# A change to a kernel

A Trainium2 kernel in raw Bass. Each change is traced through the code before it is run; then its result is given, and at the end why.

## The inputs

From the reference program:

~~~python
kernel_name = 'mk_gnn_preln_d1_gnn_r64_70a215'
_drawn_inputs = setup_inputs
def setup_inputs(seed: int=0):
    np.random.seed(seed)
    _w = jnp.asarray
    def _rec_inputs():
        import jax
        import jax.numpy as jnp
        _gk = jax.random.key(seed)
        x = -0.000202 + 1 * jax.random.normal(jax.random.fold_in(_gk, 1), (100000, 64), jnp.float32)
        _s = jax.random.randint(jax.random.fold_in(_gk, 2), (25000,), 0, 100000, jnp.int32)
        _d = jax.random.randint(jax.random.fold_in(_gk, 3), (25000,), 0, 100000, jnp.int32)
        _loop = jnp.arange(100000, dtype=jnp.int32)
        src = jnp.concatenate([_s, _d, _loop])
        dst = jnp.concatenate([_d, _s, _loop])
        _o = jnp.argsort(dst, stable=True)
        src = src[_o]
        dst = dst[_o]
        return (x, src, dst)
    x, src, dst = _rec_inputs()
    def _L0_gnn_setup():
        import jax, jax.numpy as jnp
        import numpy as np
        N = 100000
        D = 64
        H = 128
        E = 25000
        key = jax.random.key(seed)
        k_nodes, k_edges, k_w1, k_w2 = jax.random.split(key, 4)
        nodes = jax.random.normal(k_nodes, (N, D), dtype=jnp.float32)
        edges = jax.random.randint(k_edges, (E, 2), 0, N, dtype=jnp.int32)
        W1 = jax.random.normal(k_w1, (2 * D, H), dtype=jnp.float32) * (1.0 / np.sqrt(2 * D))
        b1 = jnp.zeros((H,), dtype=jnp.float32)
        W2 = jax.random.normal(k_w2, (H, D), dtype=jnp.float32) * (1.0 / np.sqrt(H))
        b2 = jnp.zeros((D,), dtype=jnp.float32)
        return {'nodes': nodes, 'edges': edges, 'W1': W1, 'b1': b1, 'W2': W2, 'b2': b2}
    _L0_gnn_all = _L0_gnn_setup()
    _L0_gnn_in = {k: v for k, v in _L0_gnn_all.items() if k in ('W1', 'b1', 'W2', 'b2')}
    del _L0_gnn_all
    return {'x': x, 'src': src, 'dst': dst, 'L0_gnn_W1': _L0_gnn_in['W1'], 'L0_gnn_b1': _L0_gnn_in['b1'], 'L0_gnn_W2': _L0_gnn_in['W2'], 'L0_gnn_b2': _L0_gnn_in['b2']}
def setup_inputs(seed=0):
    import zlib
    import numpy as np
    out = dict(_drawn_inputs(seed))
    spreads = {'L0_gnn_b1': (0.0, 0.1), 'L0_gnn_b2': (0.0, 0.1)}
    factors = {}
    for name, (base, spread) in spreads.items():
        noise = np.random.default_rng([zlib.crc32(name.encode()), seed]).standard_normal(out[name].shape)
        drawn = base * np.exp(spread * noise) if base else spread * noise
        out[name] = jnp.asarray(drawn.astype(out[name].dtype))
    for name, factor in factors.items():
        out[name] = (out[name] * factor).astype(out[name].dtype)
    return out
~~~

## The kernel

This version passes the check below. Parts that the changes do not touch are left out, as marked.

~~~python
from contextlib import ExitStack
import concourse.bass as bass
from concourse import mybir
F32 = mybir.dt.float32
BF16 = mybir.dt.bfloat16
I32 = mybir.dt.int32
ALU = mybir.AluOpType
ACT = mybir.ActivationFunctionType
AX = mybir.AxisListType
P = 128
BANK = 512
ENDS = 2
TILES = 2
SLOTS = TILES * ENDS
PER_ROUND = 2
PARTS = 3
EPS = 1e-5
FAR = 1 << 23
def gnn_layer(
    nc: bass.Bass,
    x: bass.AP,
    src: bass.AP,
# ... lines 23 to 28 left out
):
    N, D = x.shape
    E = src.shape[0]
    H = W1.shape[1]
    assert H == P and 2 * D == P
    ROUND = PER_ROUND * TILES
    COLS = -(-E // P)
    COLS += -COLS % ROUND
    LAST = E - (P - 1) * COLS
    assert 1 < LAST <= COLS
    BITS = COLS.bit_length()
    assert N << BITS < 1 << 31
    BLOCKS = -(-(COLS + 4 * TILES) * ENDS // P)
    WIDE = BLOCKS * P // ENDS
    R = 8
    CHUNK = P * R
    NCH = -(-N // CHUNK)
    NCH += NCH % 2
    OVER = NCH * CHUNK - N
    assert 0 <= OVER <= CHUNK
    LEAST = NCH + 2
    MOST = COLS // ROUND
    assert LEAST < MOST
    FILL = 25
    NF = N // (P * FILL)
    REST = N - NF * P * FILL
    REST_P = 32
    REST_R = REST // REST_P
    assert REST_P * REST_R == REST and REST_R <= FILL
    FC = 2
    FB = 3
    STEPS = (NCH - FC) // FC
    assert STEPS % FB == 0 and NCH % FC == 0
    acc = nc.dram_tensor("accumulator", [N + ENDS * P, D], F32).ap()
    dense = nc.dram_tensor("dense", [NCH * CHUNK, D], F32).ap()
    tile_rows = nc.dram_tensor("tile_rows", [WIDE * ENDS, P], F32).ap()
    with ExitStack() as ctx:
        def sb(name, shape, dt=F32):
            return ctx.enter_context(nc.sbuf_tensor(name, shape, dt))
        def sem(name):
            return ctx.enter_context(nc.semaphore(name))
        ident = sb("ident", [P, P])
        ones = sb("ones", [P, P])
        before = sb("before", [P, P], BF16)
        spare = sb("spare", [P, SLOTS])
        column = sb("column", [P, COLS])
# ... lines 75 to 91 left out
        edges = sb("edges", [P, WIDE, ENDS])
        turned_list = sb("turned_list", [P, BLOCKS, P])
        counts = sb("counts", [P, 2])
        kept = sb("kept", [P, 1])
        flags = sb("flags", [P, 4])
        zeros = sb("zeros", [P, ENDS, D])
        b2_fill = sb("b2_fill", [P, FILL, D])
        rounds_f = sb("rounds_f", [1, 2])
        rounds_i = sb("rounds_i", [1, 2], I32)
        g_idx = [sb(f"g_idx{u}", [P, SLOTS], I32) for u in range(2)]
        s_idx = [sb(f"s_idx{u}", [P, SLOTS], I32) for u in range(2)]
        rows = [sb(f"rows{u}", [P, SLOTS, D]) for u in range(2)]
        upd = [sb(f"upd{u}", [P, SLOTS, D]) for u in range(2)]
        ends = [sb(f"ends{u}", [P, SLOTS, P]) for u in range(2)]
        same = [sb(f"same{u}", [P, SLOTS, P], BF16) for u in range(2)]
        seen = [sb(f"seen{u}", [P, TILES, 3, P], BF16) for u in range(2)]
        dup = sb("dup", [P, SLOTS])
        away = sb("away", [P, SLOTS])
        e_sum = sb("e_sum", [P, SLOTS])
# ... lines 111 to 132 left out
        n_out = sb("n_out", [P, R, D])
        fs = [sb(f"fs{b}", [P, FC, R, D]) for b in range(FB)]
        fn = [sb(f"fn{b}", [P, FC, R, D]) for b in range(FB)]
        bank = [ctx.enter_context(nc.psum_tensor(f"bank{b}", [P, BANK], F32)) for b in range(8)]
        E_TURN, E_HID, E_MSG, E_UPD, N_TURN, N_HID, N_MSG = bank[0], bank[1], bank[2], bank[3], bank[4], bank[5:7], bank[7]
        padded = sem("padded")
        lists_in = sem("lists_in")
        weights_in = sem("weights_in")
        consts = sem("consts")
        zeroed = sem("zeroed")
        sums = sem("sums")
        setup = sem("setup")
        list_turned = sem("list_turned")
        list_copied = sem("list_copied")
        list_stored = sem("list_stored")
        filled = sem("filled")
        rounds_set = sem("rounds_set")
        root_table = sem("root_table")
        g_idx_set = sem("g_idx_set")
        gathered = [sem(f"gathered{u}") for u in range(2)]
        added = [sem(f"added_{n}") for n in ("src", "dst")]
        pool_steps = sem("pool_steps")
        scattered = sem("scattered")
        all_scattered = sem("all_scattered")
        ends_in = [sem(f"ends_in{u}") for u in range(2)]
# ... lines 158 to 169 left out
        e_turned = sem("e_turned")
        e_hT_set = sem("e_hT_set")
# ... lines 172 to 193 left out
        n_msg_made = sem("n_msg_made")
        n_out_set = sem("n_out_set")
        n_stored = sem("n_stored")
        n_out_free = sem("n_out_free")
        f_in = [sem(f"f_in{b}") for b in range(FB)]
        f_stored = [sem(f"f_stored{b}") for b in range(FB)]
        f_out_set = sem("f_out_set")
        COUNTED = 7
        FILL_MADE = COUNTED + 5
        KEPT = FILL_MADE + 4
        LISTED = KEPT + 3 + 4 * BITS + 7
        SETUP_DONE = LISTED + 3 + 1
        N_FILLS = NF + 1
        ALL_WEIGHTS = 16 * 6
        ALL_CONSTS = 6
        GROUPS = [list(range(b, min(b + 4, BLOCKS))) for b in range(0, BLOCKS, 4)]
        assert len(GROUPS) <= 6
        block = ctx.enter_context(nc.Block())
        def flat(a):
            return a.rearrange("p s d -> p (s d)")
        def each(a):
            return a.unsqueeze(2).to_broadcast([a.shape[0], a.shape[1], D])
        def columns(k, first):
            return flat(edges[:, bass.ds(k * ROUND + first, TILES), :])
        def by_tile(a):
            return a[:].rearrange("p (t e) q -> p t e q", e=ENDS)
        def by_tile_column(k, first):
            return edges[:, bass.ds(k * ROUND + first, TILES), :]
        def by_end(a, end):
            return a[:].rearrange("p (t e) -> p t e", e=ENDS)[:, :, end]
        def more_rounds(engine):
            engine.wait_ge(rounds_set, 1)
            return engine.value_load(rounds_i[0:1, 0:1], min_val=0, max_val=MOST - LEAST)
        @block.sync
        def _(sp):
            sp.wait_ge(padded, 3)
            for raw, first in ((s_raw, src), (d_raw, dst)):
                for lo, hi in ((0, 112), (112, P - 1)):
                    sp.dma_start(raw[lo:hi, :], first[lo * COLS:hi * COLS].rearrange("(p n) -> p n", n=COLS)
                                 ).then_inc(lists_in, 16)
                sp.dma_start(raw[P - 1:P, 0:LAST], first[(P - 1) * COLS:E][None, :]).then_inc(lists_in, 16)
            for lo, hi in ((0, 112), (112, P - 1)):
                sp.dma_start(d_next[lo:hi, :], dst[lo * COLS + 1:hi * COLS + 1].rearrange("(p n) -> p n", n=COLS)
                             ).then_inc(lists_in, 16)
            sp.dma_start(d_next[P - 1:P, 0:LAST - 1], dst[(P - 1) * COLS + 1:E][None, :]).then_inc(lists_in, 16)
            sp.wait_ge(setup, FILL_MADE)
            for c in range(NF):
                sp.dma_start(acc[c * P * FILL:(c + 1) * P * FILL, :].rearrange("(p r) d -> p r d", p=P),
                             b2_fill[:]).then_inc(filled, 16)
            sp.dma_start(acc[NF * P * FILL:N, :].rearrange("(p r) d -> p r d", p=REST_P),
                         b2_fill[0:REST_P, 0:REST_R]).then_inc(filled, 16)
            def load_ends(u, first_row):
                sp.dma_start(flat(ends[u][:]),
                             tile_rows[bass.ds(first_row, SLOTS), :].rearrange("s q -> (s q)").partition_broadcast(P)
                             ).then_inc(ends_in[u], 16)
            def load_x(first):
                sp.dma_start(nx[:], x[bass.ds(first, CHUNK), :].rearrange("(p r) d -> p r d", p=P)).then_inc(n_in, 16)
            def sp_round(k, load, old):
                for u in range(2):
                    sp.wait_ge(same_set, k * 2 + (u + 1))
                    load_ends(u, k * (ROUND * ENDS) + (u + 2) * SLOTS)
                if load:
                    sp.wait_ge(n_xh_set, k + 1)
                    load_x(k * CHUNK + (CHUNK - OVER))
                if old:
                    sp.wait_ge(n_out_set, k)
                    sp.dma_start(dense[bass.ds(k * CHUNK - CHUNK, CHUNK), :].rearrange("(p r) d -> p r d", p=P),
                                 n_out[:]).then_inc(n_stored, 16)
                    sp.wait_ge(n_stored, k * 16)
                    sp.sem_inc(n_out_free, 1)
            sp.sem_inc(n_out_free, 1)
            load_x(0)
            sp.wait_ge(list_stored, 16 * len(GROUPS))
            for u in range(2):
                load_ends(u, u * SLOTS)
            more = more_rounds(sp)
            sp_round(0, True, False)
            with sp.Fori(1, NCH - 1) as k:
                sp_round(k, True, True)
            sp_round(NCH - 1, False, True)
            sp_round(NCH, False, True)
            with sp.Fori(NCH + 1, more + LEAST) as k:
                sp_round(k, False, False)
            sp.wait_ge(all_scattered, 1)
            def load_step(b, first):
                for to, whence, at in ((fs, acc, first), (fn, dense, first + OVER)):
                    sp.dma_start(to[b][:], whence[bass.ds(at, FC * CHUNK), :].rearrange("(c p r) d -> p c r d", p=P, c=FC)
                                 ).then_inc(f_in[b], 16)
# ... lines 282 to 288 left out
            with sp.Fori(1, STEPS // FB) as k:
                for b in range(FB):
                    sp.wait_ge(f_stored[b], k * 16 + (16 if b == 0 else 0))
                    load_step(b, k * (FC * FB * CHUNK) + (FC * b * CHUNK - OVER))
            sp.wait_ge(f_stored[0], 16 * (STEPS // FB + 1))
            load_step(0, FC * STEPS * CHUNK - OVER)
        @block.gpsimd
        def _(pool):
            nc.gpsimd.memset(zeros[:], 0.0).then_inc(zeroed, 1)
            nc.gpsimd.memset(ones[:], 1.0).then_inc(consts, 1)
            nc.gpsimd.memset(eps[:], EPS).then_inc(consts, 1)
            pool.wait_ge(consts, 1)
            nc.gpsimd.affine_select(out=ident[:], in_=ones[:], compare_op=ALU.is_equal, fill=0.0, base=0,
                                    pattern=[[-1, P]], channel_multiplier=1).then_inc(consts, 1)
            nc.gpsimd.affine_select(out=before[:], in_=ones[:], compare_op=ALU.is_gt, fill=0.0, base=0,
                                    pattern=[[-1, P]], channel_multiplier=1).then_inc(consts, 1)
            nc.gpsimd.iota(column[:], [[1, COLS]], base=0, channel_multiplier=0,
                           allow_small_or_imprecise_dtypes=True).then_inc(consts, 1)
            nc.gpsimd.iota(spare[:], [[0, TILES], [P, ENDS]], base=N, channel_multiplier=1,
                           allow_small_or_imprecise_dtypes=True).then_inc(consts, 1)
            pool.wait_ge(zeroed, 1)
            for end in range(ENDS):
                pool.dma_start(acc[N + end * P:N + (end + 1) * P, :], zeros[:, end, :]).then_inc(added[end], 16)
            pool.sem_inc(scattered, 1)
            def gather(u, s):
                pool.indirect_dma_start(
                    out=rows[u][:, s, :], out_offset=None, in_=x[:, :],
                    in_offset=bass.IndirectOffsetOnAxis(ap=g_idx[u][:, s:s + 1], axis=0)).then_inc(gathered[u], 16)
            def scatter_tile(u, t, k):
                if t == 0:
                    pool.wait_ge(e_upd_set, k * 2 + (u + 1))
                    pool.wait_ge(s_idx_set, k * 2 + (u + 1))
                    pool.sem_inc(pool_steps, 1)
                done = k * (16 * ROUND) + 16 * (u * TILES + t + 1)
                for end in range(ENDS):
                    pool.wait_ge(added[end], done)
                pool.sem_inc(pool_steps, 1)
                for end in range(ENDS):
                    s = ENDS * t + end
                    pool.indirect_dma_start(
                        out=acc[:, :], out_offset=bass.IndirectOffsetOnAxis(ap=s_idx[u][:, s:s + 1], axis=0),
                        in_=upd[u][:, s, :], in_offset=None, compute_op=ALU.add).then_inc(added[end], 16)
                if t == 0:
                    pool.sem_inc(scattered, 1)
            more = more_rounds(pool)
            for i in range(3):
                pool.wait_ge(g_idx_set, i + 1)
                if i == 2:
                    pool.wait_ge(e_centred, 1)
                for s in range(SLOTS):
                    gather(i % 2, s)
            pool.wait_ge(filled, 16 * N_FILLS)
            with pool.Fori(0, more + (LEAST - 1)) as k:
                for u in range(2):
                    pool.wait_ge(g_idx_set, k * 2 + (u + 4))
                    pool.wait_ge(e_centred, k * 2 + (u + 2))
                    pool.sem_inc(pool_steps, 1)
                    for t in range(TILES):
                        for end in range(ENDS):
                            gather(1 - u, ENDS * t + end)
                        scatter_tile(u, t, k)
# ... lines 350 to 352 left out
            for i in range(ENDS):
                pool.wait_ge(added[i], more * (16 * ROUND) + 16 * (LEAST * ROUND + 1))
            pool.sem_inc(all_scattered, 1)
        @block.scalar
        def _(act):
# ... lines 358 to 360 left out
            act.dma_start(w2[:], W2).then_inc(weights_in, 16)
            act.dma_start(b1c[:], b1[:, None]).then_inc(weights_in, 16)
            act.dma_start(b2r[:], b2.partition_broadcast(P)).then_inc(weights_in, 16)
            act.wait_ge(consts, ALL_CONSTS)
            nc.scalar.activation(root_of[:], eps[:], ACT.Sqrt).then_inc(root_table, 1)
            for n, group in enumerate(GROUPS):
                act.wait_ge(list_turned, n + 1)
                nc.scalar.copy(turned_list[:, group[0]:group[-1] + 1, :],
                               bank[n][:, 0:len(group) * P].rearrange("p (b q) -> p b q", q=P)).then_inc(list_copied, 1)
                act.wait_ge(list_copied, n + 1)
                act.dma_start(
                    tile_rows[group[0] * P:(group[-1] + 1) * P, :].rearrange("(b p) q -> p b q", p=P),
                    turned_list[:, group[0]:group[-1] + 1, :]).then_inc(list_stored, 16)
            act.wait_ge(weights_in, ALL_WEIGHTS)
            def square_pair(m):
                act.wait_ge(e_centred, m)
                nc.scalar.activation(e_sq[:], e_cen[:], ACT.Square).then_inc(e_squared, 1)
            def root_pair(m):
                act.wait_ge(e_var_set, m)
                nc.scalar.activation(e_std[:], e_var[:], ACT.Sqrt, bias=eps[:], scale=1.0 / D).then_inc(e_std_set, 1)
            def turn_pair(m):
                act.wait_ge(e_turned, m)
                nc.scalar.copy(e_hT[:], E_TURN[:, 0:TILES * P]).then_inc(e_hT_set, 1)
            def part_pair(which, whole, ready, n):
                act.wait_ge(ready, n)
                nc.scalar.copy(e_part[:, which], whole[:]).then_inc(e_part_set, 1)
            def sum_pair(v, m):
                act.wait_ge(scattered, m)
                act.wait_ge(e_upd_made, m)
                nc.scalar.copy(flat(upd[v][:]), E_UPD[:, 0:SLOTS * D]).then_inc(e_upd_set, 1)
            def act_slot(u, k, new, first=False):
                n, m = k * 2 + (u + 1), k * 2 + (u + 2)
                if not first:
                    sum_pair(1 - u, k * 2 + u)
                square_pair(m)
                root_pair(m)
                act.wait_ge(e_hid_made, n)
                nc.scalar.activation(e_hid[:].rearrange("p e t n -> p (e t n)"), E_HID[:], ACT.Relu,
                                     bias=b1c[:]).then_inc(e_hid_set, 1)
                if new and u == 1:
                    act.wait_ge(n_turned, k + 1)
                    nc.scalar.copy(n_hT[:], N_TURN[:]).then_inc(n_hT_set, 1)
                turn_pair(m)
                if new and u == 0:
                    act.wait_ge(n_centred, k + 1)
                    nc.scalar.activation(n_sq[:], n_cen[:], ACT.Square).then_inc(n_squared, 1)
                part_pair(0, e_msg, e_msg_set, n)
                if new and u == 0:
                    act.wait_ge(n_var_set, k + 1)
                    nc.scalar.activation(n_std[:], n_var[:], ACT.Sqrt, bias=eps[:], scale=1.0 / D
                                         ).then_inc(n_std_set, 1)
                for half in range(2):
                    if new and u == 1:
                        act.wait_ge(n_hid_made, k * 2 + (half + 1))
                        nc.scalar.activation(n_hid[:, half], N_HID[half][:], ACT.Relu, bias=b1c[:]
                                             ).then_inc(n_hid_set, 1)
                    if half == 0:
                        part_pair(1, e_rest, e_rest_set, n)
            more = more_rounds(act)
            square_pair(1)
            root_pair(1)
            turn_pair(1)
            for u in range(2):
                act_slot(u, 0, True, first=(u == 0))
            with act.Fori(1, NCH) as k:
                for u in range(2):
                    act_slot(u, k, True)
            with act.Fori(NCH, more + LEAST) as k:
                for u in range(2):
                    act_slot(u, k, False)
            sum_pair(1, more * PER_ROUND + LEAST * PER_ROUND)
            def store_step(b, first, count):
                act.wait_ge(f_out_set, count)
                act.dma_start(out[bass.ds(first, FC * CHUNK), :].rearrange("(c p r) d -> p c r d", p=P, c=FC),
                              fs[b][:]).then_inc(f_stored[b], 16)
            act.wait_ge(f_out_set, 1)
            act.dma_start(out[0:CHUNK, :].rearrange("(p r) d -> p r d", p=P), fs[0][:, 0]).then_inc(f_stored[0], 16)
            act.wait_ge(f_stored[0], 16)
            act.dma_start(out[CHUNK - OVER:2 * CHUNK - OVER, :].rearrange("(p r) d -> p r d", p=P), fs[0][:, 1]
# ... lines 440 to 449 left out
        def _(dve):
            count = [0]
            def step(ins):
                count[0] += 1
                ins.then_inc(setup, 1)
                dve.wait_ge(setup, count[0])
            nc.vector.memset(s_raw[:], -1).then_inc(padded, 1)
            nc.vector.memset(d_raw[:], -1).then_inc(padded, 1)
# ... lines 458 to 474 left out
            dve.wait_ge(weights_in, ALL_WEIGHTS)
            step(nc.vector.tensor_scalar(b2_fill[:], b2r[:].unsqueeze(1).to_broadcast([P, FILL, D]),
                                         flags[:, 2:3], None, ALU.mult))
            assert count[0] == FILL_MADE
            step(nc.vector.tensor_scalar(drop[:], s_raw[:], 0.0, None, ALU.is_ge))
            step(nc.vector.scalar_tensor_tensor(out=keep[:], in0=loop_e[:], scalar=flags[:, 3:4], in1=drop[:],
                                                op0=ALU.mult, op1=ALU.add))
            step(nc.vector.tensor_scalar(drop[:], keep[:], -1.0, 1.0, ALU.mult, ALU.add))
            step(nc.vector.tensor_reduce(kept[:], keep[:], AX.X, ALU.add))
            assert count[0] == KEPT
            step(nc.vector.tensor_tensor_scan(loop_e[:], drop[:], drop[:], 0.0, ALU.add, ALU.max))
            step(nc.vector.tensor_tensor(shift_i[:], loop_e[:], keep[:], ALU.mult))
            step(nc.vector.scalar_tensor_tensor(out=packed[:, 0], in0=s_raw[:], scalar=BITS, in1=shift_i[:],
                                                op0=ALU.logical_shift_left, op1=ALU.bitwise_or))
            for b in range(BITS):
                old, new, far = packed[:, b % 2], packed[:, (b + 1) % 2], 1 << b
                step(nc.vector.tensor_scalar(moves[:], old, 31 - b, 31, ALU.logical_shift_left,
                                             ALU.arith_shift_right))
                step(nc.vector.scalar_tensor_tensor(out=new, in0=moves[:], scalar=-1, in1=old,
                                                    op0=ALU.bitwise_xor, op1=ALU.bitwise_and))
                step(nc.vector.copy_predicated(new[:, 0:COLS - far], moves[:, far:], old[:, far:]))
                step(nc.vector.copy_predicated(d_raw[:, 0:COLS - far], moves[:, far:], d_raw[:, far:]))
            step(nc.vector.tensor_scalar(shift_i[:], packed[:, BITS % 2], BITS, None, ALU.arith_shift_right))
            step(nc.vector.tensor_copy(edges[:, 0:COLS, 0], shift_i[:]))
            step(nc.vector.tensor_copy(edges[:, 0:COLS, 1], d_raw[:]))
            step(nc.vector.tensor_copy(flat(edges[:, COLS:, :]), spare[:, 0:1].to_broadcast([P, (WIDE - COLS) * ENDS])))
            step(nc.vector.tensor_scalar(moves[:], column[:], kept[:, 0:1], None, ALU.is_ge))
            for e in range(ENDS):
                step(nc.vector.copy_predicated(edges[:, 0:COLS, e], moves[:], spare[:, 0:1].to_broadcast([P, COLS])))
            assert count[0] == LISTED
            dve.wait_ge(sums, 2)
            step(nc.vector.tensor_reduce(rounds_f[:, 0:1], bank[6][0:1, 0:P], AX.X, ALU.max))
            step(nc.vector.tensor_scalar(rounds_f[:, 1:2], rounds_f[:, 0:1], float(ROUND - 1 - LEAST * ROUND), 0.0,
                                         ALU.add, ALU.max))
            step(nc.vector.tensor_copy(rounds_i[:, 1:2], rounds_f[:, 1:2]))
            nc.vector.tensor_scalar(rounds_i[:, 0:1], rounds_i[:, 1:2], ROUND.bit_length() - 1, None,
                                    ALU.arith_shift_right).then_inc(rounds_set, 1)
            step(nc.vector.tensor_tensor(w1s[:], w1[:], w1x[:], ALU.add))
            assert count[0] == SETUP_DONE
            def prepare(u, cols):
                nc.vector.tensor_scalar(g_idx[u][:], cols, float(N - 1), None, ALU.min).then_inc(g_idx_set, 1)
            def centre_pair(u, m):
                nc.vector.tensor_reduce(e_sum[:], rows[u][:], AX.X, ALU.add).then_inc(e_summed, 1)
                dve.wait_ge(e_summed, m)
                nc.vector.scalar_tensor_tensor(out=e_cen[:], in0=each(e_sum[:]), scalar=-1.0 / D, in1=rows[u][:],
                                               op0=ALU.mult, op1=ALU.add).then_inc(e_centred, 1)
            def var_pair(m):
                dve.wait_ge(e_squared, m)
                nc.vector.tensor_reduce(e_var[:], e_sq[:], AX.X, ALU.add).then_inc(e_var_set, 1)
            def node_pair(m):
                dve.wait_ge(e_std_set, m)
                nc.vector.reciprocal(e_inv[:], e_std[:]).then_inc(e_inv_set, 1)
                dve.wait_ge(e_inv_set, m)
                nc.vector.scalar_tensor_tensor(out=e_h[:], in0=e_cen[:], scalar=0.0, in1=each(e_inv[:]),
                                               op0=ALU.max, op1=ALU.mult).then_inc(e_h_set, 1)
            def dve_slot(u, k, new, old):
                n, m = k * 2 + (u + 1), k * 2 + (u + 2)
                dve.wait_ge(ends_in[u], k * 16 + 16)
# ... lines 533 to 541 left out
                nc.vector.tensor_tensor(seen[u][:, :, 0:2], by_tile(same[u]),
                                        before[:].unsqueeze(1).unsqueeze(1).to_broadcast([P, TILES, ENDS, P]),
                                        ALU.mult).then_inc(seen_set, 1)
                var_pair(m)
                dve.wait_ge(seen_set, k * 4 + (2 * u + 2))
                nc.vector.tensor_reduce(by_end(dup, 0), seen[u][:, :, 0], AX.X, ALU.add).then_inc(dup_set, 1)
                nc.vector.tensor_reduce(by_end(dup, 1), seen[u][:, :, 1:3].rearrange("p t c q -> p t (c q)"), AX.X,
                                        ALU.add).then_inc(dup_set, 1)
# ... lines 550 to 555 left out
                nc.vector.scalar_tensor_tensor(out=away[:], in0=dup[:], scalar=0.0, in1=spare[:],
                                               op0=ALU.is_gt, op1=ALU.mult).then_inc(away_set, 1)
                if new and u == 0:
                    dve.wait_ge(n_summed, k + 1)
                    nc.vector.scalar_tensor_tensor(out=n_cen[:], in0=each(n_sum[:]), scalar=-1.0 / D, in1=nx[:],
                                                   op0=ALU.mult, op1=ALU.add).then_inc(n_centred, 1)
                if old and u == 1:
                    dve.wait_ge(n_msg_made, k)
                    dve.wait_ge(n_out_free, k)
                    nc.vector.scalar_tensor_tensor(out=n_out[:], in0=N_MSG[:].rearrange("p (r d) -> p r d", r=R),
                                                   scalar=flags[:, 2:3], in1=n_xh[:], op0=ALU.mult,
                                                   op1=ALU.add).then_inc(n_out_set, 1)
                prepare(1 - u, columns(k, (u + 3) * TILES))
                dve.wait_ge(e_msg_made, n)
# ... lines 570 to 572 left out
                if new and u == 0:
                    dve.wait_ge(n_squared, k + 1)
                    nc.vector.tensor_reduce(n_var[:], n_sq[:], AX.X, ALU.add).then_inc(n_var_set, 1)
                dve.wait_ge(e_msg_set, n)
                dve.wait_ge(e_part_set, k * 4 + (2 * u + 1))
                nc.vector.tensor_tensor(e_rest[:], e_msg[:], e_part[:, 0], ALU.subtract).then_inc(e_rest_set, 1)
                if new and u == 0:
                    dve.wait_ge(n_std_set, k + 1)
                    nc.vector.reciprocal(n_inv[:], n_std[:]).then_inc(n_inv_set, 1)
                    dve.wait_ge(n_inv_set, k + 1)
                    nc.vector.scalar_tensor_tensor(out=n_h[:], in0=n_cen[:], scalar=0.0, in1=each(n_inv[:]),
                                                   op0=ALU.max, op1=ALU.mult).then_inc(n_h_set, 1)
                if new and u == 1:
                    dve.wait_ge(n_h_set, k + 1)
                    nc.vector.tensor_tensor(n_xh[:], nx[:], n_h[:], ALU.add).then_inc(n_xh_set, 1)
                dve.wait_ge(e_rest_set, n)
                dve.wait_ge(e_part_set, k * 4 + (2 * u + 2))
                nc.vector.tensor_tensor(e_part[:, 2], e_rest[:], e_part[:, 1], ALU.subtract).then_inc(e_split_set, 1)
                dve.wait_ge(away_set, n)
                dve.wait_ge(scattered, n)
                nc.vector.tensor_tensor(s_idx[u][:], columns(k, u * TILES), away[:], ALU.max).then_inc(s_idx_set, 1)
            more = more_rounds(dve)
            for i in range(3):
                if i == 2:
                    dve.wait_ge(gathered[0], 16 * SLOTS)
                    centre_pair(0, 1)
                prepare(i % 2, flat(edges[:, i * TILES:(i + 1) * TILES, :]))
            var_pair(1)
            node_pair(1)
            for u in range(2):
                dve_slot(u, 0, True, False)
            with dve.Fori(1, NCH) as k:
                for u in range(2):
                    dve_slot(u, k, True, True)
            for u in range(2):
                dve_slot(u, NCH, False, True)
            with dve.Fori(NCH + 1, more + LEAST) as k:
                for u in range(2):
                    dve_slot(u, k, False, False)
            def sum_step(b, landed):
                dve.wait_ge(f_in[b], landed)
                nc.vector.tensor_tensor(fs[b][:], fs[b][:], fn[b][:], ALU.add).then_inc(f_out_set, 1)
            for t in range(FB):
                sum_step(t, 64 if t == 0 else 32)
            with dve.Fori(1, STEPS // FB) as k:
                for b in range(FB):
                    sum_step(b, k * 32 + (64 if b == 0 else 32))
            sum_step(0, 32 * (STEPS // FB) + 64)
        @block.tensor
        def _(pe):
            pe.wait_ge(consts, ALL_CONSTS)
            pe.wait_ge(setup, COUNTED)
            nc.tensor.matmul(bank[7][:, 0:2], ones[:], counts[:], start=True, stop=True).then_inc(sums, 1)
            pe.wait_ge(setup, KEPT)
            nc.tensor.transpose(bank[6][0:1, 0:P], kept[:], ident[:]).then_inc(sums, 1)
            pe.wait_ge(setup, LISTED)
            for n, group in enumerate(GROUPS):
                for b in group:
                    last = nc.tensor.transpose(bank[n][:, (b % 4) * P:(b % 4 + 1) * P],
                                               flat(edges[:, b * P // ENDS:(b + 1) * P // ENDS, :]), ident[:])
                last.then_inc(list_turned, 1)
            pe.wait_ge(weights_in, ALL_WEIGHTS)
            pe.wait_ge(setup, SETUP_DONE)
            pe.wait_ge(list_copied, len(GROUPS))
            def turn_pair(m):
                pe.wait_ge(e_h_set, m)
                for t in range(TILES):
                    last = nc.tensor.transpose(E_TURN[:, t * P:(t + 1) * P],
                                               flat(e_h[:, ENDS * t:ENDS * (t + 1), :]), ident[:])
                last.then_inc(e_turned, 1)
            def turn_chunk(k):
                pe.wait_ge(n_h_set, k + 1)
                for r in range(R // 2):
                    last = nc.tensor.transpose(N_TURN[:, r * P:(r + 1) * P], flat(n_h[:, 2 * r:2 * r + 2, :]), ident[:])
                last.then_inc(n_turned, 1)
            def hidden_chunk(k):
                pe.wait_ge(n_hT_set, k + 1)
                for half in range(2):
                    part = slice(half * D, half * D + D)
                    nc.tensor.matmul(N_HID[half][:], w1s[part, :], n_hT[part, :], start=True, stop=True
                                     ).then_inc(n_hid_made, 1)
            def message_chunk(k, half):
                pe.wait_ge(n_hid_set, k * 2 + (half - 1))
                for r in range(R // 2):
                    o = (2 * r + half) * D
                    last = nc.tensor.matmul(N_MSG[:, o:o + D], n_hid[:, half, r * P:(r + 1) * P], w2[:],
                                            start=True, stop=True)
                if half == 1:
                    last.then_inc(n_msg_made, 1)
            def sum_pair(v, n):
                pe.wait_ge(e_split_set, n)
                pe.wait_ge(same_set, n)
                pe.wait_ge(seen_set, n * 2)
                for t in range(TILES):
                    src_s, dst_s = ENDS * t, ENDS * t + 1
# ... lines 668 to 674 left out
                last.then_inc(e_upd_made, 1)
            def pe_slot(u, k, new, old, first=False):
                n, m = k * 2 + (u + 1), k * 2 + (u + 2)
                if not first:
                    sum_pair(1 - u, k * 2 + u)
                pe.wait_ge(e_hT_set, n)
                for end, w in enumerate((w1, w1x)):
                    last = nc.tensor.matmul(E_HID[:, end * TILES * P:(end + 1) * TILES * P], w[:], e_hT[:],
                                            start=True, stop=True)
                last.then_inc(e_hid_made, 1)
                if old and u == 0:
                    message_chunk(k, 0)
                if new and u == 1:
                    turn_chunk(k)
                turn_pair(m)
                pe.wait_ge(e_hid_set, n)
                for t in range(TILES):
                    for end in range(ENDS):
                        s = ENDS * t + end
                        last = nc.tensor.matmul(E_MSG[:, s * D:(s + 1) * D], e_hid[:, end, t, :], w2[:],
                                                start=True, stop=True)
                last.then_inc(e_msg_made, 1)
                if old and u == 0:
                    message_chunk(k, 1)
                if new and u == 1:
                    hidden_chunk(k)
            more = more_rounds(pe)
            turn_pair(1)
            for u in range(2):
                pe_slot(u, 0, True, False, first=(u == 0))
            with pe.Fori(1, NCH) as k:
                for u in range(2):
                    pe_slot(u, k, True, True)
            for u in range(2):
                pe_slot(u, NCH, False, True)
            with pe.Fori(NCH + 1, more + LEAST) as k:
                for u in range(2):
                    pe_slot(u, k, False, False)
            sum_pair(1, more * PER_ROUND + LEAST * PER_ROUND)
_INS = ["x", "src", "dst", "L0_gnn_W1", "L0_gnn_b1", "L0_gnn_W2", "L0_gnn_b2"]
def kernel(**inputs):
# ... lines 716 to 721 left out
    for name in _INS:
        a = _np.ascontiguousarray(inputs[name])
        arrays[f"in_{name}_dram"] = a
        args.append(nc.dram_tensor(f"in_{name}_dram", a.shape, _mybir.dt.from_np(a.dtype), kind="ExternalInput").ap())
    out = nc.dram_tensor("out_dram", arrays["in_x_dram"].shape, _mybir.dt.float32, kind="ExternalOutput").ap()
# ... lines 727 to 730 left out
~~~

## The check

Each version is built for the chip and then run in the instruction-level simulator with its race detector on. The run must end, and the outputs must be finite and agree with the reference within bounds. A version can fail by a data race, a semaphore race, a deadlock, NaN or inf, wrong values, a read of memory that it has not written, or a refusal by the build. The simulator fills memory that was never written with NaN and refuses most reads of bytes that still belong to an earlier tile.

## Change 1, to the kernel above

~~~diff
--- before.py
+++ after.py
@@ -49,6 +49,11 @@
     LEAST = NCH + 2
     MOST = COLS // ROUND
     assert LEAST < MOST
+    SPREAD = 2 * ROUND
+    TAIL = LEAST * ROUND - SPREAD
+    TAIL_W = WIDE - TAIL
+    TAIL_BLOCK = TAIL * ENDS // P
+    assert (TAIL + SPREAD) * ENDS <= (TAIL_BLOCK + 1) * P and P * TAIL_W < 1 << 24
     FILL = 25
     NF = N // (P * FILL)
     REST = N - NF * P * FILL
@@ -62,6 +67,7 @@
     acc = nc.dram_tensor("accumulator", [N + ENDS * P, D], F32).ap()
     dense = nc.dram_tensor("dense", [NCH * CHUNK, D], F32).ap()
     tile_rows = nc.dram_tensor("tile_rows", [WIDE * ENDS, P], F32).ap()
+    tail_rows = nc.dram_tensor("tail_rows", [P * TAIL_W, ENDS], F32).ap()
     with ExitStack() as ctx:
         def sb(name, shape, dt=F32):
             return ctx.enter_context(nc.sbuf_tensor(name, shape, dt))
@@ -98,6 +104,20 @@
         b2_fill = sb("b2_fill", [P, FILL, D])
         rounds_f = sb("rounds_f", [1, 2])
         rounds_i = sb("rounds_i", [1, 2], I32)
+        rank = sb("rank", [P, SPREAD])
+        stay = sb("stay", [P, SPREAD])
+        none = sb("none", [P, 1])
+        tail_n = sb("tail_n", [P, P])
+        upto = sb("upto", [P, P])
+        tail_end = sb("tail_end", [P, P])
+        ended = sb("ended", [P, SPREAD, P])
+        ended_at = sb("ended_at", [P, SPREAD, P])
+        whose = sb("whose", [P, SPREAD])
+        its_first = sb("its_first", [P, SPREAD])
+        row = sb("row", [P, SPREAD])
+        row_is = sb("row_is", [P, SPREAD])
+        fits = sb("fits", [P, 1])
+        row_i = sb("row_i", [P, SPREAD], I32)
         g_idx = [sb(f"g_idx{u}", [P, SLOTS], I32) for u in range(2)]
         s_idx = [sb(f"s_idx{u}", [P, SLOTS], I32) for u in range(2)]
         rows = [sb(f"rows{u}", [P, SLOTS, D]) for u in range(2)]
@@ -145,6 +165,13 @@
         list_turned = sem("list_turned")
         list_copied = sem("list_copied")
         list_stored = sem("list_stored")
+        tail_summed = sem("tail_summed")
+        tail_steps = sem("tail_steps")
+        tail_idx_set = sem("tail_idx_set")
+        tail_stored = sem("tail_stored")
+        tail_in = sem("tail_in")
+        tail_turned = sem("tail_turned")
+        tail_copied = sem("tail_copied")
         filled = sem("filled")
         rounds_set = sem("rounds_set")
         root_table = sem("root_table")
@@ -200,12 +227,13 @@
         f_out_set = sem("f_out_set")
         COUNTED = 7
         FILL_MADE = COUNTED + 5
-        KEPT = FILL_MADE + 4
+        KEPT = FILL_MADE + 6
+        FITS = 2
         LISTED = KEPT + 3 + 4 * BITS + 7
-        SETUP_DONE = LISTED + 3 + 1
+        SETUP_DONE = LISTED + 4 + 1
         N_FILLS = NF + 1
         ALL_WEIGHTS = 16 * 6
-        ALL_CONSTS = 6
+        ALL_CONSTS = 9
         GROUPS = [list(range(b, min(b + 4, BLOCKS))) for b in range(0, BLOCKS, 4)]
         assert len(GROUPS) <= 6
         block = ctx.enter_context(nc.Block())
@@ -242,6 +270,8 @@
                              b2_fill[:]).then_inc(filled, 16)
             sp.dma_start(acc[NF * P * FILL:N, :].rearrange("(p r) d -> p r d", p=REST_P),
                          b2_fill[0:REST_P, 0:REST_R]).then_inc(filled, 16)
+            sp.wait_ge(setup, LISTED)
+            sp.dma_start(tail_rows.rearrange("(p n) e -> p n e", p=P), edges[:, TAIL:, :]).then_inc(tail_stored, 16)
             def load_ends(u, first_row):
                 sp.dma_start(flat(ends[u][:]),
                              tile_rows[bass.ds(first_row, SLOTS), :].rearrange("s q -> (s q)").partition_broadcast(P)
@@ -252,13 +282,14 @@
                 for u in range(2):
                     sp.wait_ge(same_set, k * 2 + (u + 1))
                     load_ends(u, k * (ROUND * ENDS) + (u + 2) * SLOTS)
+                if old:
+                    sp.wait_ge(n_out_set, k)
+                    sp.dma_start(dense[bass.ds(k * CHUNK - CHUNK, CHUNK), :].rearrange("(p r) d -> p r d", p=P),
+                                 n_out[:]).then_inc(n_stored, 16)
                 if load:
                     sp.wait_ge(n_xh_set, k + 1)
                     load_x(k * CHUNK + (CHUNK - OVER))
                 if old:
-                    sp.wait_ge(n_out_set, k)
-                    sp.dma_start(dense[bass.ds(k * CHUNK - CHUNK, CHUNK), :].rearrange("(p r) d -> p r d", p=P),
-                                 n_out[:]).then_inc(n_stored, 16)
                     sp.wait_ge(n_stored, k * 16)
                     sp.sem_inc(n_out_free, 1)
             sp.sem_inc(n_out_free, 1)
@@ -268,6 +299,7 @@
                 load_ends(u, u * SLOTS)
             more = more_rounds(sp)
             sp_round(0, True, False)
+            sp.wait_ge(list_stored, 16 * (len(GROUPS) + 1))
             with sp.Fori(1, NCH - 1) as k:
                 sp_round(k, True, True)
             sp_round(NCH - 1, False, True)
@@ -306,6 +338,12 @@
                            allow_small_or_imprecise_dtypes=True).then_inc(consts, 1)
             nc.gpsimd.iota(spare[:], [[0, TILES], [P, ENDS]], base=N, channel_multiplier=1,
                            allow_small_or_imprecise_dtypes=True).then_inc(consts, 1)
+            nc.gpsimd.iota(rank[:], [[P, SPREAD]], base=0, channel_multiplier=1,
+                           allow_small_or_imprecise_dtypes=True).then_inc(consts, 1)
+            nc.gpsimd.iota(stay[:], [[1, SPREAD]], base=0, channel_multiplier=TAIL_W,
+                           allow_small_or_imprecise_dtypes=True).then_inc(consts, 1)
+            nc.gpsimd.iota(none[:], [[0, 1]], base=TAIL_W - 1, channel_multiplier=TAIL_W,
+                           allow_small_or_imprecise_dtypes=True).then_inc(consts, 1)
             pool.wait_ge(zeroed, 1)
             for end in range(ENDS):
                 pool.dma_start(acc[N + end * P:N + (end + 1) * P, :], zeros[:, end, :]).then_inc(added[end], 16)
@@ -337,6 +375,15 @@
                     pool.wait_ge(e_centred, 1)
                 for s in range(SLOTS):
                     gather(i % 2, s)
+                if i == 1:
+                    pool.wait_ge(tail_idx_set, 1)
+                    pool.wait_ge(tail_stored, 16)
+                    pool.wait_ge(list_turned, len(GROUPS))
+                    pool.sem_inc(pool_steps, 1)
+                    for c in range(SPREAD):
+                        pool.indirect_dma_start(
+                            out=edges[:, TAIL + c, :], out_offset=None, in_=tail_rows[:, :],
+                            in_offset=bass.IndirectOffsetOnAxis(ap=row_i[:, c:c + 1], axis=0)).then_inc(tail_in, 16)
             pool.wait_ge(filled, 16 * N_FILLS)
             with pool.Fori(0, more + (LEAST - 1)) as k:
                 for u in range(2):
@@ -422,6 +469,12 @@
             turn_pair(1)
             for u in range(2):
                 act_slot(u, 0, True, first=(u == 0))
+            act.wait_ge(tail_turned, 1)
+            act.wait_ge(list_stored, 16 * len(GROUPS))
+            nc.scalar.copy(turned_list[:, TAIL_BLOCK, :], E_TURN[:, TILES * P:(TILES + 1) * P]).then_inc(tail_copied, 1)
+            act.wait_ge(tail_copied, 1)
+            act.dma_start(tile_rows[TAIL_BLOCK * P:(TAIL_BLOCK + 1) * P, :], turned_list[:, TAIL_BLOCK, :]
+                          ).then_inc(list_stored, 16)
             with act.Fori(1, NCH) as k:
                 for u in range(2):
                     act_slot(u, k, True)
@@ -481,6 +534,8 @@
                                                 op0=ALU.mult, op1=ALU.add))
             step(nc.vector.tensor_scalar(drop[:], keep[:], -1.0, 1.0, ALU.mult, ALU.add))
             step(nc.vector.tensor_reduce(kept[:], keep[:], AX.X, ALU.add))
+            step(nc.vector.tensor_scalar(tail_n[:], kept[:].to_broadcast([P, P]), float(-TAIL), 0.0, ALU.add, ALU.max))
+            step(nc.vector.tensor_scalar(upto[:], before[:], -1.0, 1.0, ALU.mult, ALU.add))
             assert count[0] == KEPT
             step(nc.vector.tensor_tensor_scan(loop_e[:], drop[:], drop[:], 0.0, ALU.add, ALU.max))
             step(nc.vector.tensor_tensor(shift_i[:], loop_e[:], keep[:], ALU.mult))
@@ -502,11 +557,20 @@
             for e in range(ENDS):
                 step(nc.vector.copy_predicated(edges[:, 0:COLS, e], moves[:], spare[:, 0:1].to_broadcast([P, COLS])))
             assert count[0] == LISTED
+            tail_count = [0]
+            def tail_step(ins):
+                tail_count[0] += 1
+                ins.then_inc(tail_steps, 1)
+                dve.wait_ge(tail_steps, tail_count[0])
+            dve.wait_ge(tail_summed, 1)
+            tail_step(nc.vector.tensor_copy(tail_end[:], bank[5][:, 0:P]))
+            tail_step(nc.vector.tensor_scalar(fits[:], tail_end[:, P - 1:P], float(SPREAD * P), None, ALU.is_le))
             dve.wait_ge(sums, 2)
             step(nc.vector.tensor_reduce(rounds_f[:, 0:1], bank[6][0:1, 0:P], AX.X, ALU.max))
             step(nc.vector.tensor_scalar(rounds_f[:, 1:2], rounds_f[:, 0:1], float(ROUND - 1 - LEAST * ROUND), 0.0,
                                          ALU.add, ALU.max))
-            step(nc.vector.tensor_copy(rounds_i[:, 1:2], rounds_f[:, 1:2]))
+            step(nc.vector.tensor_scalar(rounds_f[:, 0:1], fits[0:1, :], -1.0, 1.0, ALU.mult, ALU.add))
+            step(nc.vector.tensor_tensor(rounds_i[:, 1:2], rounds_f[:, 1:2], rounds_f[:, 0:1], ALU.mult))
             nc.vector.tensor_scalar(rounds_i[:, 0:1], rounds_i[:, 1:2], ROUND.bit_length() - 1, None,
                                     ALU.arith_shift_right).then_inc(rounds_set, 1)
             step(nc.vector.tensor_tensor(w1s[:], w1[:], w1x[:], ALU.add))
@@ -591,9 +655,28 @@
                 dve.wait_ge(away_set, n)
                 dve.wait_ge(scattered, n)
                 nc.vector.tensor_tensor(s_idx[u][:], columns(k, u * TILES), away[:], ALU.max).then_inc(s_idx_set, 1)
+            def deal_tail():
+                tail_step(nc.vector.tensor_tensor(ended[:], tail_end[:].unsqueeze(1).to_broadcast([P, SPREAD, P]),
+                                                  rank[:].unsqueeze(2).to_broadcast([P, SPREAD, P]), ALU.is_le))
+                tail_step(nc.vector.tensor_reduce(whose[:], ended[:], AX.X, ALU.add))
+                tail_step(nc.vector.tensor_tensor(ended_at[:], tail_end[:].unsqueeze(1).to_broadcast([P, SPREAD, P]),
+                                                  ended[:], ALU.mult))
+                tail_step(nc.vector.tensor_reduce(its_first[:], ended_at[:], AX.X, ALU.max))
+                tail_step(nc.vector.scalar_tensor_tensor(out=row[:], in0=whose[:], scalar=float(TAIL_W), in1=rank[:],
+                                                         op0=ALU.mult, op1=ALU.add))
+                tail_step(nc.vector.tensor_tensor(row[:], row[:], its_first[:], ALU.subtract))
+                tail_step(nc.vector.tensor_scalar(row_is[:], rank[:], tail_end[:, P - 1:P], None, ALU.is_lt))
+                tail_step(nc.vector.scalar_tensor_tensor(out=row[:], in0=row[:], scalar=none[:], in1=row_is[:],
+                                                         op0=ALU.subtract, op1=ALU.mult))
+                tail_step(nc.vector.tensor_scalar(row[:], row[:], none[:], None, ALU.add))
+                tail_step(nc.vector.tensor_tensor(row[:], row[:], stay[:], ALU.subtract))
+                tail_step(nc.vector.scalar_tensor_tensor(out=row[:], in0=row[:], scalar=fits[:], in1=stay[:],
+                                                         op0=ALU.mult, op1=ALU.add))
+                nc.vector.tensor_copy(row_i[:], row[:]).then_inc(tail_idx_set, 1)
             more = more_rounds(dve)
             for i in range(3):
                 if i == 2:
+                    deal_tail()
                     dve.wait_ge(gathered[0], 16 * SLOTS)
                     centre_pair(0, 1)
                 prepare(i % 2, flat(edges[:, i * TILES:(i + 1) * TILES, :]))
@@ -601,6 +684,7 @@
             node_pair(1)
             for u in range(2):
                 dve_slot(u, 0, True, False)
+            dve.wait_ge(tail_in, 16 * SPREAD)
             with dve.Fori(1, NCH) as k:
                 for u in range(2):
                     dve_slot(u, k, True, True)
@@ -625,6 +709,7 @@
             nc.tensor.matmul(bank[7][:, 0:2], ones[:], counts[:], start=True, stop=True).then_inc(sums, 1)
             pe.wait_ge(setup, KEPT)
             nc.tensor.transpose(bank[6][0:1, 0:P], kept[:], ident[:]).then_inc(sums, 1)
+            nc.tensor.matmul(bank[5][:, 0:P], tail_n[:], upto[:], start=True, stop=True).then_inc(tail_summed, 1)
             pe.wait_ge(setup, LISTED)
             for n, group in enumerate(GROUPS):
                 for b in group:
@@ -702,6 +787,12 @@
             turn_pair(1)
             for u in range(2):
                 pe_slot(u, 0, True, False, first=(u == 0))
+            pe.wait_ge(tail_in, 16 * SPREAD)
+            pe.wait_ge(e_hT_set, PER_ROUND + 1)
+            nc.tensor.transpose(E_TURN[:, TILES * P:(TILES + 1) * P],
+                                flat(edges[:, TAIL_BLOCK * P // ENDS:(TAIL_BLOCK + 1) * P // ENDS, :]), ident[:]
+                                ).then_inc(tail_turned, 1)
+            pe.wait_ge(tail_copied, 1)
             with pe.Fori(1, NCH) as k:
                 for u in range(2):
                     pe_slot(u, k, True, True)
~~~

### Trace

1. Hunks in diff order.
 - Constants: SPREAD, TAIL, TAIL_W, TAIL_BLOCK and an assert.
 - DRAM `tail_rows`.
 - SBUF: rank, stay, none, tail_n, upto, tail_end, ended, ended_at, whose, its_first, row, row_is, fits, row_i.
 - Seven semaphores.
 - KEPT +6, LISTED unchanged in form, SETUP_DONE +4+1, ALL_CONSTS 9, an unused FITS.
 - sp: store of the edges tail; `sp_round` puts the dense store before `load_x`; a wait on list_stored for one more group.
 - pool: three iotas; eight indirect gathers into `edges` after i==1.
 - act: tail copy from E_TURN and a store to tile_rows.
 - dve: tail_n, upto, tail_end, fits, rounds scaled by 1-fits, `deal_tail`, wait on tail_in.
 - pe: matmul into bank 5, tail transpose into bank 0.

2. Numbers. E=150000, COLS=1172, LAST=1156, BITS=11, BLOCKS=19, WIDE=1216, NCH=98, OVER=352, LEAST=100, MOST=293. SPREAD=8, TAIL=392, TAIL_W=824, TAIL_BLOCK=784//128=6. The assert needs 800<=896 and 105472<2^24; both hold. GROUPS has 5 members, on banks 0 to 4. SBUF grows by about 10 KiB per partition against large slack: the visible buffers, plus about ten hidden COLS-wide ones, come to some 126 KiB.

3. Step counts. Between FILL_MADE and KEPT: drop, keep, drop, kept, tail_n, upto = 6. After LISTED, on `setup`: reduce, max, 1-fits, product = 4, then w1s. Tail steps count on `tail_steps`. Consts: ones, eps, ident, before, column, spare, rank, stay, none = 9. All agree.

4. Are rank, stay, none and before written before DVE reads them? Part of the DVE prologue is left out. For the three iotas the visible chain is enough: pe waits `consts, ALL_CONSTS` (9) before its first matmul, and DVE waits `tail_summed` before `deal_tail`. For `before`, the first new read is upto. The flags it follows appear to come from pe's counts matmul, which also stands behind consts 9, but that DVE wait is unseen. Nothing printed contradicts it.

5. Prefix sum. `before[k,q]` is 1 where k-q>0, so upto is 1 where k<=q. The matmul gives tail_end[m,q] = sum over k<=q of max(kept_k-392, 0), the same on every partition, exact below 2^24. Bank 5 is also N_HID[0]; its next writer is hidden_chunk(0), behind n_hT_set, which needs n_h made by DVE long after the tail_end copy. The list transposes stop at bank 4. No overlap.

6. Row formula. rank = 128c+p. `whose` counts the q with tail_end<=rank, which is the owning partition; `its_first` is the largest ended total. row = 824*whose + rank - its_first, the owner's tail element. Example: totals 5, 5, 9; rank 6 gives whose=2, its_first=5, row=1649, which is partition 2, element 1. Correct, and zero-length partitions are skipped. For rank>=total, row_is=0 leaves none = 824p+823, the own partition's column 1215, filled with spare N+p. Then (row-stay)*fits+stay gives 824p+c when it does not fit, the identity. The largest index is 105471, in bounds. The conversion to I32 is of exact integers.

7. Rounds. If the total is <=1024, rounds_f[1]*0=0, so more=0 and columns 0..399 are processed: each partition's first 392 entries plus 8 dealt columns. Nothing is lost, as all excess ranks lie below 1024. Otherwise the old count stands. rounds_f[0] is overwritten only after its consumer's `step` wait, and fits was waited through tail_steps.

8. Can the dealt tiles break duplicate handling? Neighbouring ranks now often share a dst within one tile. `seen[u][:, :, 0:2]` multiplies the same-matrix of both ends by `before`, and dup end 1 reduces c=1:3, so dst-dst and cross matches are detected and sent to away. sum_pair's matmuls are left out. Padding is N+p per partition, as before, which keeps the spare rows distinct.

9. Writers and readers of edges columns 392..399. The gathers start after `tail_idx_set` 1 (DVE writes done), `tail_stored` 16 (sp read landed) and `list_turned` 5 (pe reads done). The source is DRAM, so there is no in-place hazard. The first DVE read of column 392 is prepare at k=96, u=1 (384+8), beyond `dve.wait_ge(tail_in, 128)`. All eight gathers add 16 to one semaphore and both waiters ask for the full total. The Trainium skill's DMA page warns of partial fills when DMAs share a semaphore; that bites only a wait below the total in flight, and none exists here. In k=0 DVE reads columns up to 9 only.

10. tail_rows store. `sp.wait_ge(setup, LISTED)` stands before it; edges[:, 392:, :] is fully written by then (COLS: filled with spare). Shapes are [128,824,2] on both sides.

11. Bank 0. Is E_TURN[:,256:384] written while act reads the bank? pe waits `e_hT_set` 3; act's copies are turn_pair(1), (2), (3), so the third is complete. Act then reads after `tail_turned`, and pe waits `tail_copied` before loop trip k=1, its next write of the bank. The PSUM page's bank-and-quadrant rule is thereby met with semaphores. Transposes accumulate nothing, so cleared bits harm nobody.

12. turned_list block 6 and tile_rows 768..895. Act waits `list_stored` 80, so the earlier store has finished reading the slot and writing the rows; then copy, wait, store. The transposed columns 384..447 match rows 768..895. Could sp's wait of 80 be met by the sixth store? It is issued only after 80. Does sp read those rows early? Round k reads from row 8k+8, so row 768 comes at k=95; `sp.wait_ge(list_stored, 96)` stands after round 0.

13. Deadlock? Pool at i==1 needs tail_idx_set; DVE makes it in deal_tail after two prepares, before waiting gathered[0], which pool has already issued at i=0. It also needs list_turned, made by pe in its prologue, and tail_stored from sp, which needs only LISTED. pe then waits tail_in and e_hT_set 3; act's third turn copy needs turn_pair(3), already in pe_slot(1,0). The rest of act_slot(1,0) needs increments of DVE slot 1, whose last wait is for `scattered` 2. That comes from pool's scatter_tile(0,0,0), fed by e_upd_set 1 and s_idx_set 1 from the same first round. Act reaches tail_turned, stores, sp gets 96, and loads for k=1 were already issued in sp_round(0). No cycle.

14. sp_round reorder. In dve_slot(1,k), n_out_set reaches k before n_xh_set reaches k+1, so the new order follows the production order. The wait for n_stored 16k comes before the n_out_free increment. DVE at k=1 needs n_out_free 1 (initial); at k=2 it needs 2, from sp_round(1), whose load waits n_xh_set 2, already due in slot (1,1). nx is overwritten only after n_xh_set. At k=97 and 98 no load is made. It holds.

15. Operand legality. Pointer scalars are [P,1] fp32 (none, fits, tail_end column); broadcasts are SBUF inputs; pool touches only SBUF and DRAM; one PSUM input in the tail_end copy. Nothing illegal found.

16. Weighing. No fault is established. The riskiest new access is the gather that overwrites edges 392..399, closed by `pool.wait_ge(list_turned, len(GROUPS))`, `pool.wait_ge(tail_stored, 16)` and the DVE and pe waits on `tail_in`. What remains is the unseen DVE prologue and sum_pair. The forecast is that the version passes.

Verdict before the run: it passes the check (chance of passing: 88 in 100).

### Result

The version passed the check.

## Why change 1 passed

A near version failed with a data race:

~~~text
PsumBankConflict: PSUM bank conflict (core 0): Activation READ(bank0) and the earlier PE WRITE(bank0) both use PSUM bank 0, partitions 0-31, and nothing orders them: the earlier instruction is PE instruction #65 and engine Activation is only synchronized with PE instructions through #58.
Prior Instruction I-1602 :  PE Matmult wait:S[tail_in]>=128 out=[dt.float32@bank0_set+256:[[512, 128], [1, 128]]] in=[dt.float32@ident_set:[[128, 128], [1, 128]], dt.float32@edges_set+768:[[2432, 128], [1, 128]]] start_tensor_calc=True stop_tensor_calc=True is_transpose=True tile_size=(128, 128) tile_position=(0, 0)  update:S[tail_turned]++1
[cut]
~~~

From that version to this one:

~~~diff
--- before.py
+++ after.py
@@ -789,7 +789,9 @@
                 pe_slot(u, 0, True, False, first=(u == 0))
             pe.wait_ge(tail_in, 16 * SPREAD)
+            pe.wait_ge(e_hT_set, PER_ROUND + 1)
             nc.tensor.transpose(E_TURN[:, TILES * P:(TILES + 1) * P],
                                 flat(edges[:, TAIL_BLOCK * P // ENDS:(TAIL_BLOCK + 1) * P // ENDS, :]), ident[:]
                                 ).then_inc(tail_turned, 1)
+            pe.wait_ge(tail_copied, 1)
             with pe.Fori(1, NCH) as k:
                 for u in range(2):
~~~

The weakest place is PSUM bank 0. The tail transpose writes `E_TURN[:, TILES * P:(TILES + 1) * P]`, while ScalarE copies `E_TURN[:, 0:TILES * P]` in the same bank and the same partitions. Disjoint columns do not help: by the Trainium skill's PSUM page, two engines must be kept apart by bank and quadrant.

`pe.wait_ge(e_hT_set, PER_ROUND + 1)` waits for 3. ScalarE's copies for pairs 1, 2 and 3 each add one, so the last of them before the loop has finished. `act.wait_ge(tail_turned, 1)` then orders the tail copy after the transpose, and `pe.wait_ge(tail_copied, 1)` holds back the loop's next bank 0 write.

The near version lacks both PE waits. Its message names the transpose into `bank0_set+256`, gated only by `S[tail_in]>=128`, against an Activation read synchronized with PE only through #58, while the transpose is #65. The tail copy waits on `tail_turned`, so that read is likely pair 3's copy in `act_slot(1, 0, True)`. The `e_hT_set` wait removes this pair. The `tail_copied` wait covers the opposite side, ScalarE's tail read against the next `turn_pair`; removing it alone was not run.

On a chip. No chip run of this version is shown, and a pass in the simulator leaves that open.

The trace in hindsight. The forecast was right. Step 11 decided it: it asked about bank 0, counted three copies, and closed both sides with the two waits that the near version lacks. Step 16 ranked the gather into `edges` as riskiest instead; that access is ordered by the lines quoted there, but the near run broke in bank 0. Step 4 (the DVE prologue's order after `before`), step 8 (the cross matches in `seen`) and step 2 (the size of hidden buffers) rested on left-out lines or an estimate. The pass settles these for the simulator and for the inputs run. It does not show that the branch with `fits` equal to 0 was exercised.

To carry over. When a change adds a TensorE write to free columns of a PSUM bank that ScalarE already reads, check for a wait on ScalarE's last earlier read before the write, and a wait on the new read before TensorE's next write of that bank.
